# A change to a kernel

A Trainium2 kernel in raw Bass. Each change is traced through the code before it is run; then its result is given, and at the end why.

## The inputs

From the reference program:

~~~python
kernel_name = 'mk_adj_resnorm_d1_adj_r2_1f7e69'
_drawn_inputs = setup_inputs
def setup_inputs(seed: int=0):
    np.random.seed(seed)
    _w = jnp.asarray
    def _rec_inputs():
        import jax
        import jax.numpy as jnp
        _gk = jax.random.key(seed)
        x = -0.0001071 + 1.001 * jax.random.normal(jax.random.fold_in(_gk, 1), (8, 1500, 64), jnp.float32)
        _w = (1.0 + jnp.arange(1500, dtype=jnp.float32)) ** (-0.5)
        _w = _w / _w.mean()
        _pij = jnp.clip(0.0106667 * _w[:, None] * _w[None, :], 0.0, 1.0)
        _a = jax.random.uniform(jax.random.fold_in(_gk, 2), (8, 1500, 1500)) < _pij
        _af = _a.astype(jnp.float32)
        adj = _af
        return (x, adj)
    x, adj = _rec_inputs()
    def _L0_gnn_setup():
        import jax, jax.numpy as jnp
        import numpy as np
        B, N, F = (2, 1500, 64)
        H, OUT, ATT = (4, 16, 16)
        DENSITY = 0.01
        key = jax.random.key(seed)
        ks = jax.random.split(key, 6)
        h = jax.random.normal(ks[0], (B, N, F), dtype=jnp.float32)
        a = (jax.random.uniform(ks[1], (B, N, N)) < DENSITY).astype(jnp.float32)
        glorot = lambda k, shape: jax.random.uniform(k, shape, jnp.float32, -1.0, 1.0) * jnp.sqrt(6.0 / (shape[-2] + shape[-1]))
        kernel = glorot(ks[2], (H, F, OUT))
        attention_kernel = glorot(ks[3], (H, F, ATT))
        attention_kernel_2 = glorot(ks[4], (H, F, ATT))
        bias = jax.random.normal(ks[5], (1, 1, H, OUT), dtype=jnp.float32) * 0.01
        return {'h': h, 'a': a, 'kernel': kernel, 'attention_kernel': attention_kernel, 'attention_kernel_2': attention_kernel_2, 'bias': bias}
    _L0_gnn_all = _L0_gnn_setup()
    _L0_gnn_in = {k: v for k, v in _L0_gnn_all.items() if k in ('kernel', 'attention_kernel', 'attention_kernel_2', 'bias')}
    del _L0_gnn_all
    return {'x': x, 'adj': adj, 'L0_gnn_kernel': _L0_gnn_in['kernel'], 'L0_gnn_attention_kernel': _L0_gnn_in['attention_kernel'], 'L0_gnn_attention_kernel_2': _L0_gnn_in['attention_kernel_2'], 'L0_gnn_bias': _L0_gnn_in['bias']}
def setup_inputs(seed=0):
    import zlib
    import numpy as np
    out = dict(_drawn_inputs(seed))
    spreads = {}
    factors = {'L0_gnn_bias': 7.56}
    for name, (base, spread) in spreads.items():
        noise = np.random.default_rng([zlib.crc32(name.encode()), seed]).standard_normal(out[name].shape)
        drawn = base * np.exp(spread * noise) if base else spread * noise
        out[name] = jnp.asarray(drawn.astype(out[name].dtype))
    for name, factor in factors.items():
        out[name] = (out[name] * factor).astype(out[name].dtype)
    return out
~~~

## The kernel

This version passes the check below. Parts that the changes do not touch are left out, as marked.

~~~python
from contextlib import ExitStack
import concourse.bass as bass
from concourse import mybir
F32 = mybir.dt.float32
BF16 = mybir.dt.bfloat16
I16 = mybir.dt.int16
I32 = mybir.dt.int32
ALU = mybir.AluOpType
ACT = mybir.ActivationFunctionType
AX_X = mybir.AxisListType.X
P = 128
B, N, F, H, D = 8, 1500, 64, 4, 16
NT = 12
NPAD = NT * P
TAIL = N - (NT - 1) * P
SJ = 4
NS = NT // SJ
W = SJ * P
WIDTH = (W, W, N - 2 * W)
HF = H * D
OW = 32
STEP = 1
UNITS = H // STEP
SV = NT * UNITS
VB = NS * SV
GB = NS * NT
BUFS = 6 // STEP
PROBS = 4
BIG = 2.0 ** 100
GAIN = 4.0
LOW = 0.05
EPS = 1e-5
EDGE_BITS, NO_EDGE_BITS = 16512.0, -4992.0
FLOOR = 2.0 ** -40
SELF_PART = (0, 0, 1, 1, 0, 2)
OTHER_PART = (0, 1, 0, 1, 2, 0)
KR = D * len(SELF_PART)
SAFE = 60.0
ROOT_STEPS = 3
ROOT = 3 + 3 * ROOT_STEPS
NEWTON = NS + ROOT - 1
SPLITS = 6 * NS
MAXIMA = NT * H
PARTS = 7
CONSTS = 4
STACK_DMAS = 2 * len(SELF_PART)
TAIL_CUT = 80
EDGE_INCS = (16 * NS, 16 * NS, 16 * NS, 16 * (NS + 1))
TURNS = 16 * SJ
XT_ROUNDS = 2
PROJ_ROUNDS = XT_ROUNDS + NS
VALS_ROUNDS = PROJ_ROUNDS + 2
PREP_ROUNDS = VALS_ROUNDS + 2
ROUNDS = PREP_ROUNDS + NS
VALUES_LAG = 2
LIFT_LAG = 3
ORDER = (("s", 0), ("l", 0), ("s", 1), ("l", 1), ("s", 2), ("l", 2), ("s", 3), ("l", 3), ("v", 0))
PREP_AT = [36, 40, 74, 78, 82, 86, 90, 120, 124]
OUT_AT = 13
NUMER_AT = 4
FINISH_AT = (None, 16, 19, 22, 25, 28, 31, 34, 45)
ROOT_AT = 46
ROOT_EVERY = 4
_USES = [n for _, n in sorted([(v, n) for n, v in enumerate(PREP_AT)]
                              + [(SV * k + OUT_AT, -1 - k) for k in range(NS)])]
PREP_PLACE = [1 + _USES.index(k) for k in range(PREP_ROUNDS)]
OUT_PLACE = [1 + _USES.index(-1 - k) for k in range(NS)]
OUT_PLACE_LAST = [1, 2, 3]
def gat_layer(nc, x, adj, w_feat, w_self, w_other, bias, out):
    with ExitStack() as ctx:
        def sb(name, shape, dt):
            return ctx.enter_context(nc.sbuf_tensor(name, shape, dt))
        def sem(name):
            return ctx.enter_context(nc.semaphore(name))
        w_proj = sb("w_proj", [F, 2 * HF], F32)
        w_val = sb("w_val", [F, HF], F32)
        bias_rep = sb("bias_rep", [P, HF], F32)
        ident = sb("ident", [P, P], F32)
        head_sum = sb("head_sum", [P, OW], F32)
        x_sb = [sb(f"x_sb{p}", [P, NT, F], F32) for p in range(2)]
        xT = sb("xT", [F, NPAD], F32)
        proj = sb("proj", [P, NPAD], F32)
        rest = sb("rest", [P, NPAD], F32)
        parts = [sb(f"part{k}", [P, NPAD], BF16) for k in range(3)]
        self_st = [sb(f"self_st{p}", [KR + 3, H, NPAD], BF16) for p in range(2)]
        other_st = [sb(f"other_st{p}", [KR + 3, H, NPAD], BF16) for p in range(2)]
        vals = [sb(f"vals{p}", [P, NT, H, OW], F32) for p in range(2)]
        edges = [sb(f"edges{j}", [P, N], F32) for j in range(SJ)]
        mask = [sb(f"mask{j}", [P, NPAD], BF16) for j in range(SJ)]
# ... lines 90 to 108 left out
        parts_dram = nc.dram_tensor("parts_dram", (3, P, NPAD), BF16).ap()
        z = ctx.enter_context(nc.psum_tensor("z", [P, 6, 512], F32))
        numer = ctx.enter_context(nc.psum_tensor("numer", [P, 512], F32))
        misc = ctx.enter_context(nc.psum_tensor("misc", [P, 512], F32))
        weights_in = sem("weights_in")
        x_in = sem("x_in")
        edges_in = [sem(f"edges_in{j}") for j in range(SJ)]
        consts = sem("consts")
        misc_full = sem("misc_full")
        misc_free = sem("misc_free")
        splits = sem("splits")
        stacks_in = sem("stacks_in")
# ... lines 121 to 136 left out
        pads = sem("pads")
        x_pads = sem("x_pads")
        mask_pads = sem("mask_pads")
        ident_ready = sem("ident_ready")
        vals_init = sem("vals_init")
        parts_out = sem("parts_out")
# ... lines 143 to 151 left out
        shift_rows = sem("shift_rows")
        ones_rows = sem("ones_rows")
        stored = [sem(f"stored{p}") for p in range(2)]
        block = ctx.enter_context(nc.Block())
        def at(b, per, n):
            return b * per + n
        def use(b, n):
            return b * ROUNDS + (PREP_ROUNDS - 1 + n)
        def batches(batch):
            for b in range(B):
                batch(b, b % 2, first=b == 0, last=b == B - 1)
        @block.sync
        def _(sp):
            def load_x(b, buf):
                sp.dma_start(x_sb[buf][:, 0:NT - 1, :],
                             x[b, 0:(NT - 1) * P, :].rearrange("(j p) f -> p j f", p=P)).then_inc(x_in, 16)
                sp.dma_start(x_sb[buf][0:TAIL, NT - 1, :], x[b, (NT - 1) * P:N, :]).then_inc(x_in, 16)
            def load_edges(b, st, j):
                r0 = (st * SJ + j) * P
                if r0 + P <= N:
                    sp.dma_start(edges[j][:, :], adj[b, r0:r0 + P, :]).then_inc(edges_in[j], 16)
                else:
                    sp.dma_start(edges[j][0:TAIL_CUT, :], adj[b, r0:r0 + TAIL_CUT, :]).then_inc(edges_in[j], 16)
                    sp.dma_start(edges[j][TAIL_CUT:TAIL, :], adj[b, r0 + TAIL_CUT:N, :]).then_inc(edges_in[j], 16)
            def turn(par, st, j):
                rows = P if (st % NS * SJ + j + 1) * P <= N else 96
                sp.dma_start_transpose(maskT[(par + st) % 2][:, :, j * P:j * P + rows],
                                       mask[j][0:rows, :]).then_inc(mask_in, 16)
            def stack(buf, k, done, written):
                sp.wait_ge(splits, done + (NS, 4 * NS, 6 * NS)[k])
                sp.dma_start(parts_dram[k, :, :], parts[k][:, :]).then_inc(parts_out, 16)
                sp.wait_ge(parts_out, written + 16 * (k + 1))
                for g in range(len(SELF_PART)):
                    rows = slice(g * D, (g + 1) * D)
                    if SELF_PART[g] == k:
                        sp.dma_start(self_st[buf][rows, :, :],
                                     parts_dram[k, 0:HF, :].rearrange("(h d) n -> d h n", h=H)).then_inc(stacks_in, 16)
                    if OTHER_PART[g] == k:
                        sp.dma_start(other_st[buf][rows, :, :],
                                     parts_dram[k, HF:2 * HF, :].rearrange("(h d) n -> d h n", h=H)
                                     ).then_inc(stacks_in, 16)
            sp.sem_inc(stored[0], 32)
            sp.sem_inc(stored[1], 32)
            sp.wait_ge(x_pads, 2)
            load_x(0, 0)
            sp.dma_start(w_proj[:, 0:HF].rearrange("f (h d) -> f h d", h=H),
                         w_self.rearrange("h f d -> f h d")).then_inc(weights_in, 16)
            sp.dma_start(w_proj[:, HF:2 * HF].rearrange("f (h d) -> f h d", h=H),
                         w_other.rearrange("h f d -> f h d")).then_inc(weights_in, 16)
            sp.dma_start(w_val[:, :].rearrange("f (h d) -> f h d", h=H),
                         w_feat.rearrange("h f d -> f h d")).then_inc(weights_in, 16)
            sp.dma_start(bias_rep[:, :],
                         bias.rearrange("a b h d -> (a b) (h d)").broadcast_to([P, HF])).then_inc(weights_in, 16)
            for j in range(SJ):
                load_edges(0, 0, j)
            for k in range(3):
                stack(0, k, 0, 0)
            for j in range(SJ):
                sp.wait_ge(mask_made, j + 1)
                turn(0, 0, j)
                load_edges(0, 1, j)
            def large_scores(b, par):
                with sp.Fori(0, NT - 1) as t:
                    sp.wait_ge(big_read, at(b, MAXIMA, 2) + t * H)
                    sp.dma_start(rest[:, 0:N], adj[b, bass.ts(t, P), :]).then_inc(big_adj_in, 16)
                sp.wait_ge(big_read, at(b, MAXIMA, 2 + (NT - 1) * H))
                sp.dma_start(rest[0:TAIL, 0:N], adj[b, (NT - 1) * P:N, :]).then_inc(big_adj_in, 16)
                sp.wait_ge(big_parts, at(b, PARTS, PARTS))
                sp.wait_ge(shift_rows, b + 1)
                for k in range(3):
                    sp.dma_start(self_st[par][KR + k:KR + k + 1, :, :].rearrange("p h (j n) -> p (h j) n", n=P),
                                 max_part[k][:, :]).then_inc(shift_in, 16)
            def store(b, par):
                sp.wait_ge(normed, at(b, 1, 2))
                sp.dma_start(out[b, 0:(NT - 1) * P, :].rearrange("(j p) f -> p j f", p=P),
                             cent[par][:, 0:NT - 1, :]).then_inc(stored[par], 16)
                sp.dma_start(out[b, (NT - 1) * P:N, :], cent[par][0:TAIL, NT - 1, :]).then_inc(stored[par], 16)
            def batch(b, par, first=False, last=False):
                sp.wait_ge(safe_ready, at(b, 1, 1))
                small = sp.value_load(safe[par][0:1, 0:1], min_val=0, max_val=1)
                with sp.If(small == 0):
                    large_scores(b, par)
                with sp.Else():
                    sp.sem_inc(big_adj_in, 16 * NT)
                    sp.sem_inc(shift_in, 16 * 3)
                for st in range(NS):
                    if not (last and st == NS - 1):
                        for j in range(SJ):
                            if j == 0:
                                sp.wait_ge(masked, at(b, VB, st * SV))
                            sp.wait_ge(mask_made, at(b, NT, (st + 1) * SJ + j + 1))
                            turn(par, st + 1, j)
                            if st + 2 < NS:
                                load_edges(b, st + 2, j)
                            elif not last:
                                load_edges(b + 1, st + 2 - NS, j)
                    if st == 0 and not last:
                        sp.wait_ge(resid, at(b, NS, 1))
                        load_x(b + 1, 1 - par)
                    if st == 1 and not last:
                        for k in range(3):
                            stack(1 - par, k, at(b, SPLITS, SPLITS), at(b, 48, 48))
                if not first:
                    store(b - 1, 1 - par)
                if last:
                    store(b, par)
# ... lines 258 to 261 left out
        def _(pool):
            pool.sem_inc(normed, 1)
            pool.memset(ident[:, :], 0.0).then_inc(consts, 1)
            pool.wait_ge(consts, 1)
            pool.affine_select(out=ident[:, :], in_=ident[:, :], compare_op=ALU.not_equal, fill=1.0, base=0,
                               pattern=[[-1, P]], channel_multiplier=1).then_inc(ident_ready, 1)
            for j in range(SJ):
                pool.memset(mask[j][:, N:NPAD].bitcast(I16), NO_EDGE_BITS).then_inc(mask_pads, 1)
            def make_mask(b, st, j):
                i = st * SJ + j
                rows = P if (i % NT + 1) * P <= N else TAIL
                per = EDGE_INCS[j]
                pool.wait_ge(edges_in[j], at(b, per, per + 16 if st == NS else
                                             per if st == NS - 1 else 16 * (st + 1)))
                if i >= SJ:
                    pool.wait_ge(mask_in, at(b, NS * TURNS, st * TURNS))
                pool.tensor_scalar(mask[j][0:rows, 0:N].bitcast(I16), edges[j][0:rows, :],
                                   EDGE_BITS - NO_EDGE_BITS, NO_EDGE_BITS, ALU.mult, ALU.add).then_inc(mask_made, 1)
            pool.wait_ge(mask_pads, SJ)
            for j in range(SJ):
                make_mask(0, 0, j)
            pool.memset(head_sum[:, :], 1.0).then_inc(consts, 1)
            pool.wait_ge(consts, 2)
            pool.affine_select(out=head_sum[:, :], in_=head_sum[:, :], compare_op=ALU.is_ge, fill=0.0, base=0,
                               pattern=[[-D, OW]], channel_multiplier=1).then_inc(consts, 1)
            pool.wait_ge(consts, 3)
            pool.affine_select(out=head_sum[:, :], in_=head_sum[:, :], compare_op=ALU.is_ge, fill=0.0, base=D - 1,
                               pattern=[[D, OW]], channel_multiplier=-1).then_inc(consts, 1)
            pool.wait_ge(consts, CONSTS)
            for p in range(2):
                pool.memset(other_st[p][KR:KR + 3, :, :], 1.0).then_inc(ones_rows, 1)
                pool.wait_ge(ones_rows, p + 1)
            pool.memset(self_st[0][KR:KR + 3, :, :], 0.0).then_inc(shift_rows, 1)
            pool.wait_ge(shift_rows, 1)
            def split(k, n):
                cols = slice((k % NS) * W, (k % NS + 1) * W)
                step = k // NS
                if k >= NS:
                    pool.wait_ge(splits, n + k - NS + 1)
                if step in (0, 3, 5):
                    src, dst = ((proj, parts[0]), None, None, (rest, parts[1]), None, (rest, parts[2]))[step]
                    pool.tensor_scalar(dst[:, cols], src[:, cols], 1.0, 0.0, ALU.mult, ALU.add).then_inc(splits, 1)
                elif step == 1:
                    pool.tensor_tensor(rest[:, cols], proj[:, cols], parts[0][:, cols],
                                       ALU.subtract).then_inc(splits, 1)
                elif step == 4:
                    pool.tensor_tensor(rest[:, cols], rest[:, cols], parts[1][:, cols],
                                       ALU.subtract).then_inc(splits, 1)
                else:
                    pool.tensor_tensor(proj[:, cols], proj[:, cols], proj[:, cols], ALU.mult).then_inc(splits, 1)
            def center(b, par, st):
                buf = par if st >= 0 else 1 - par
                rows = cent[buf][:, st % NS * SJ:(st % NS + 1) * SJ, :]
                pool.wait_ge(mean_ready, at(b, NS, st + 1))
                if st == 0:
                    pool.wait_ge(stored[par], (b - par) * 16 + 32)
                pool.tensor_tensor(rows, yb[:, :, :], mean[:, :].unsqueeze(2).broadcast_to([P, SJ, HF]),
                                   ALU.subtract).then_inc(centered, 1)
                pool.wait_ge(centered, at(b, NS, st + 1))
                pool.tensor_tensor(sq[:, :, :], rows, rows, ALU.mult).then_inc(squared, 1)
            def scale_rows(b, par):
                pool.wait_ge(rstd_ready, at(b, 1, 1))
                pool.tensor_tensor(cent[par][:, :, :], cent[par][:, :, :],
                                   rstd[:, :].unsqueeze(2).broadcast_to([P, NT, HF]), ALU.mult).then_inc(normed, 1)
            def batch(b, par, first=False, last=False):
                for st in range(NS):
                    if not (last and st == NS - 1):
                        for j in range(SJ):
                            make_mask(b, st + 1, j)
                    if st == 0:
                        if not last:
                            pool.wait_ge(lifted, at(b, VB, 0))
                            pool.wait_ge(mask_made, at(b, NT, 2 * SJ))
                            pool.memset(self_st[1 - par][KR:KR + 3, :, :], 0.0).then_inc(shift_rows, 1)
                            pool.wait_ge(shift_rows, b + 2)
                        if not first:
                            center(b, par, -1)
                    elif st == 1:
                        if not last:
                            pool.wait_ge(parts_out, at(b, 48, 48))
                            for k in range(SPLITS):
                                if k < NS:
                                    pool.wait_ge(misc_free, use(b, PREP_PLACE[XT_ROUNDS + k]) + 1)
                                if k == 2 * NS:
                                    center(b, par, 0)
                                split(k, at(b, SPLITS, SPLITS))
                        else:
                            center(b, par, 0)
                    else:
                        if not first:
                            scale_rows(b - 1, 1 - par)
                        center(b, par, 1)
            batches(batch)
            center(B, 0, -1)
            scale_rows(B - 1, 1)
        @block.tensor
        def _(pe):
            def xT_round(buf, r, n):
                pe.wait_ge(misc_free, n)
                for k in range(3):
                    j = 6 * r + 2 * k
                    m = nc.tensor.transpose(misc[:, k * P:(k + 1) * P],
                                            x_sb[buf][:, j:j + 2, :].rearrange("p j f -> p (j f)"), ident[:, :])
                m.then_inc(misc_full, 1)
            def proj_round(r, n):
                pe.wait_ge(misc_free, n)
                nc.tensor.matmul(misc[:, 0:W], w_proj[:, :], xT[:, r * W:(r + 1) * W],
                                 start=True, stop=True).then_inc(misc_full, 1)
            def vals_round(r, n):
                pe.wait_ge(misc_free, n)
                for c in range(8 * r, min(8 * r + 8, NT)):
                    m = nc.tensor.matmul(misc[:, (c - 8 * r) * HF:(c - 8 * r + 1) * HF], xT[:, c * P:(c + 1) * P],
                                         w_val[:, :], start=True, stop=True)
                m.then_inc(misc_full, 1)
            def norms_round(r, n, split_done):
                pe.wait_ge(misc_free, n)
                if r == 0:
                    pe.wait_ge(splits, split_done - 3 * NS)
                    for k in range(NS):
                        m = nc.tensor.matmul(misc[k * OW:(k + 1) * OW, 0:W], head_sum[:, :],
                                             proj[:, k * W:(k + 1) * W], start=True, stop=True,
                                             skip_group_check=True)
                else:
                    m = nc.tensor.transpose(misc[:, 0:P], norm[:, :], ident[:, :])
                m.then_inc(misc_full, 1)
            def prep_round(buf, r, n, split_done):
                if r < XT_ROUNDS:
                    xT_round(buf, r, n)
                elif r < PROJ_ROUNDS:
                    proj_round(r - XT_ROUNDS, n)
                elif r < VALS_ROUNDS:
                    vals_round(r - PROJ_ROUNDS, n)
                else:
                    norms_round(r - VALS_ROUNDS, n, split_done)
            def out_round(n):
                pe.wait_ge(misc_free, n)
                for j in range(SJ):
                    m = nc.tensor.transpose(misc[:, j * P:(j + 1) * P], o_sb[:, j * P:(j + 1) * P], ident[:, :])
                m.then_inc(misc_full, 1)
            pe.wait_ge(ident_ready, 1)
            pe.wait_ge(x_in, 32)
            for r in range(PREP_ROUNDS):
                if r == XT_ROUNDS:
                    pe.wait_ge(weights_in, 64)
                if r == VALS_ROUNDS:
                    pe.wait_ge(consts, CONSTS)
                    pe.wait_ge(pads, 3)
                prep_round(0, r, r + 1, SPLITS)
            def scores(v, par, i, start):
                st, c, h = v // SV, v // UNITS % NT, v % UNITS * STEP + i
                rows = slice(0, KR if start else KR + 3)
                return nc.tensor.matmul(z[:, v % BUFS * STEP + i, 0:WIDTH[st]], other_st[par][rows, h, c * P:(c + 1) * P],
                                        self_st[par][rows, h, st * W:st * W + WIDTH[st]], start=start, stop=not start,
                                        skip_group_check=True)
            def score(v, b, par):
                pe.wait_ge(expd, at(b, VB, v + 1))
                for i in range(STEP):
                    m = scores(v, par, i, True)
                m.then_inc(scored, 1)
            def lift(v, b, par):
                pe.wait_ge(masked, at(b, VB, v + 1))
                for i in range(STEP):
                    m = scores(v, par, i, False)
                m.then_inc(lifted, 1)
# ... lines 426 to 444 left out
            def large_scores(b, par):
                pe.wait_ge(expd, at(b, VB, BUFS))
                with pe.Fori(0, NT) as t:
                    large_tile(b, par, t, t * H)
                pe.wait_ge(big_parts, at(b, PARTS, 3))
                nc.tensor.transpose(z[:, 0, 0:P], row_max[:, :], ident[:, :]).then_inc(big_turned, 1)
                pe.wait_ge(big_parts, at(b, PARTS, PARTS))
            def lift_before(v, b, par):
                if v >= LIFT_LAG:
                    lift(v - LIFT_LAG, b, par)
                elif b:
                    lift(VB + v - LIFT_LAG, b - 1, 1 - par)
            def batch(b, par, first=False, last=False):
                pe.wait_ge(stacks_in, at(b, 16 * STACK_DMAS, 16 * STACK_DMAS))
                pe.wait_ge(safe_ready, at(b, 1, 1))
                small = pe.value_load(safe[par][0:1, 0:1], min_val=0, max_val=1)
                with pe.If(small == 0):
                    for v in range(LIFT_LAG):
                        lift_before(v, b, par)
                    large_scores(b, par)
                    pe.wait_ge(shift_in, at(b, 16 * 3, 16 * 3))
                    for v in range(LIFT_LAG):
                        score(v, b, par)
                with pe.Else():
                    pe.sem_inc(big_scored, MAXIMA)
                    pe.sem_inc(big_turned, 1)
                    for v in range(LIFT_LAG):
                        score(v, b, par)
                        lift_before(v, b, par)
                pe.wait_ge(shift_rows, b + 1)
                pe.wait_ge(ones_rows, 2)
                for n in range(GB):
                    for op, i in ORDER:
                        v, g = n * UNITS + i, n - VALUES_LAG
                        if op == "s":
                            if v >= LIFT_LAG:
                                score(v, b, par)
                            if v in PREP_AT and not last:
                                r = PREP_AT.index(v)
                                if r == 0:
                                    pe.wait_ge(x_in, at(b, 32, 64))
                                prep_round(1 - par, r, use(b, PREP_PLACE[r]), at(b, SPLITS, 2 * SPLITS))
                            if v % SV == OUT_AT and not (first and v == OUT_AT):
                                k = v // SV
                                pe.wait_ge(numer_free, at(b, NS, k + 1))
                                out_round(use(b, (OUT_PLACE_LAST if last else OUT_PLACE)[k]))
                        elif op == "l":
                            if v >= LIFT_LAG:
                                lift_before(v, b, par)
                        elif g >= 0:
                            values(g, b, par)
                        elif not first:
                            values(GB + g, b - 1, 1 - par)
# ... lines 498 to 504 left out
        @block.scalar
        def _(act):
            act.sem_inc(expd, BUFS)
            act.sem_inc(misc_free, 1)
            act.sem_inc(numer_free, 1)
            def take(buf, r, n):
                act.wait_ge(misc_full, n)
                if r < XT_ROUNDS:
                    for k in range(2):
                        m = nc.scalar.copy(
                            xT[:, 6 * P * r:6 * P * (r + 1)].rearrange("f (j k n) -> f j k n", k=2, n=P)[:, :, k, :],
                            misc[k * F:(k + 1) * F, 0:3 * P].rearrange("f (j n) -> f j n", n=P))
                    m.then_inc(misc_free, 1)
                elif r < PROJ_ROUNDS:
                    s0 = (r - XT_ROUNDS) * W
                    nc.scalar.copy(proj[:, s0:s0 + W], misc[:, 0:W]).then_inc(misc_free, 1)
                else:
                    c0 = 8 * (r - PROJ_ROUNDS)
                    c1 = min(c0 + 8, NT)
                    nc.scalar.copy(vals[buf][:, c0:c1, :, 0:D],
                                   misc[:, 0:(c1 - c0) * HF].rearrange("p (c h d) -> p c h d", c=c1 - c0, h=H)
                                   ).then_inc(misc_free, 1)
            def numer_out(b, st):
                act.wait_ge(pv_done, at(b, GB, (st + 1) * NT + PROBS))
                nc.scalar.copy(o_sb[:, :], numer[:, 0:W]).then_inc(numer_free, 1)
            for r in range(VALS_ROUNDS):
                if r == PROJ_ROUNDS:
                    act.wait_ge(vals_init, 4)
                take(0, r, r + 1)
            def batch(b, par, first=False, last=False):
                for v in range(VB):
                    st, g = v // SV, v // UNITS
                    act.wait_ge(lifted, at(b, VB, v + 1))
                    if v % UNITS == 0:
                        act.wait_ge(pv_done, at(b, GB, g + 1))
                    nc.scalar.activation(probs[:, g % PROBS, v % UNITS * STEP:(v % UNITS + 1) * STEP, 0:WIDTH[st]],
                                         z[:, v % BUFS * STEP:(v % BUFS + 1) * STEP, 0:WIDTH[st]], ACT.Exp, scale=LOW
                                         ).then_inc(expd, 1)
                    if v % SV == NUMER_AT and not (first and st == 0):
                        numer_out(b, st - 1)
                    if v + LIFT_LAG in PREP_AT[:VALS_ROUNDS] and not last:
                        n = PREP_AT.index(v + LIFT_LAG)
                        take(1 - par, n, use(b, PREP_PLACE[n]))
            batches(batch)
            numer_out(B, -1)
        @block.vector
        def _(dve):
# ... lines 552 to 556 left out
            for p in range(2):
                dve.memset(vals[p][:, :, :, :], 0.0).then_inc(vals_init, 1)
                dve.wait_ge(vals_init, 2 * p + 1)
                dve.memset(vals[p][:, :, :, D:D + 1], 1.0).then_inc(vals_init, 1)
            for m in (norm, row_max, row_tmp):
                dve.memset(m[:, :], 0.0).then_inc(pads, 1)
            def split(k):
                cols = slice((k % NS) * W, (k % NS + 1) * W)
                step = k // NS
                if k >= NS:
                    dve.wait_ge(splits, k - NS + 1)
                if step in (0, 3, 5):
                    src, dst = ((proj, parts[0]), None, None, (rest, parts[1]), None, (rest, parts[2]))[step]
                    if step == 0:
                        dve.wait_ge(misc_free, XT_ROUNDS + k + 2)
                    nc.vector.tensor_copy(dst[:, cols], src[:, cols]).then_inc(splits, 1)
                elif step == 1:
                    nc.vector.tensor_tensor(rest[:, cols], proj[:, cols], parts[0][:, cols],
                                            ALU.subtract).then_inc(splits, 1)
                elif step == 4:
                    nc.vector.tensor_tensor(rest[:, cols], rest[:, cols], parts[1][:, cols],
                                            ALU.subtract).then_inc(splits, 1)
                else:
                    nc.vector.tensor_tensor(proj[:, cols], proj[:, cols], proj[:, cols], ALU.mult).then_inc(splits, 1)
            def norms(buf, r, n, flags):
                dve.wait_ge(misc_full, n)
                if r == 0:
                    nc.vector.reduce_max(norm[0:NS * OW, 0:1], misc[0:NS * OW, 0:W], axis=AX_X).then_inc(misc_free, 1)
                else:
                    nc.vector.reduce_max(flag_f[0:1, 0:2 * H],
                                         misc[0:1, 0:NS * OW].rearrange("p (k c) -> p c k", c=OW)[:, 0:2 * H, :],
                                         axis=AX_X).then_inc(misc_free, 1)
                    dve.wait_ge(misc_free, n + 1)
                    nc.vector.reduce_max(flag_f[0:1, 2 * H:2 * H + 2],
                                         flag_f[0:1, 0:2 * H].rearrange("p (k h) -> p k h", h=H),
                                         axis=AX_X).then_inc(flag, 1)
                    dve.wait_ge(flag, flags + 1)
                    nc.vector.tensor_tensor(flag_f[0:1, 2 * H + 2:2 * H + 3], flag_f[0:1, 2 * H:2 * H + 1],
                                            flag_f[0:1, 2 * H + 1:2 * H + 2], ALU.mult).then_inc(flag, 1)
                    dve.wait_ge(flag, flags + 2)
                    nc.vector.tensor_scalar(flag_f[0:1, 2 * H + 3:2 * H + 4], flag_f[0:1, 2 * H + 2:2 * H + 3],
                                            1.0 / 16, SAFE * SAFE, ALU.mult, ALU.is_le).then_inc(flag, 1)
                    dve.wait_ge(flag, flags + 3)
                    nc.vector.tensor_copy(safe[buf][0:1, 0:1], flag_f[0:1, 2 * H + 3:2 * H + 4]).then_inc(safe_ready, 1)
# ... lines 601 to 681 left out
            def inverse_root(step, b):
# ... lines 683 to 693 left out
                elif step % 3 == 0:
                    nc.vector.tensor_tensor(t, y, y, ALU.mult).then_inc(newton, 1)
                elif step % 3 == 1:
                    nc.vector.scalar_tensor_tensor(t, t, -0.5, v, ALU.mult, ALU.mult).then_inc(newton, 1)
                else:
                    nc.vector.scalar_tensor_tensor(y, t, 1.5, y, ALU.add, ALU.mult
                                                   ).then_inc(rstd_ready if step == ROOT - 1 else newton, 1)
            for k in range(SPLITS):
                split(k)
            for r in range(2):
                norms(0, r, VALS_ROUNDS + r + 1, 0)
            def batch(b, par, first=False, last=False):
                dve.wait_ge(safe_ready, at(b, 1, 1))
                small = dve.value_load(safe[par][0:1, 0:1], min_val=0, max_val=1)
                with dve.If(small == 0):
                    large_scores(b)
                with dve.Else():
                    dve.sem_inc(big_read, MAXIMA)
                    dve.sem_inc(big_max, MAXIMA + NT)
                    dve.sem_inc(big_parts, PARTS)
                for v in range(VB):
                    relu_mask(v, b, par)
                    if v - LIFT_LAG in PREP_AT[VALS_ROUNDS:] and not last:
                        n = PREP_AT.index(v - LIFT_LAG)
                        norms(1 - par, n - VALS_ROUNDS, use(b, PREP_PLACE[n]), at(b, 3, 3))
                    k = v // SV
                    if v % SV in FINISH_AT and not (first and k == 0):
                        finish(FINISH_AT.index(v % SV), k - 1, b, par,
                               use(b, (OUT_PLACE_LAST if last else OUT_PLACE)[k]))
                    if v - ROOT_AT in range(0, ROOT_EVERY * ROOT, ROOT_EVERY) and not first:
                        inverse_root((v - ROOT_AT) // ROOT_EVERY, b - 1)
# ... lines 725 to 729 left out
_INS = ["x", "adj", "L0_gnn_kernel", "L0_gnn_attention_kernel", "L0_gnn_attention_kernel_2", "L0_gnn_bias"]
def kernel(**inputs):
# ... lines 732 to 737 left out
    for name in _INS:
        a = _np.ascontiguousarray(inputs[name])
        arrays[f"in_{name}"] = a
        args.append(nc.dram_tensor(f"in_{name}", a.shape, _mybir.dt.from_np(a.dtype), kind="ExternalInput").ap())
    out = nc.dram_tensor("out", (B, N, F), F32, kind="ExternalOutput").ap()
# ... lines 743 to 746 left out
~~~

## The check

Each version is built for the chip and then run in the instruction-level simulator with its race detector on. The run must end, and the outputs must be finite and agree with the reference within bounds. A version can fail by a data race, a semaphore race, a deadlock, NaN or inf, wrong values, a read of memory that it has not written, or a refusal by the build. The simulator fills memory that was never written with NaN and refuses most reads of bytes that still belong to an earlier tile.

## Change 1, to the kernel above

~~~diff
--- before.py
+++ after.py
@@ -1,3 +1,4 @@
+import struct
 from contextlib import ExitStack
 import concourse.bass as bass
 from concourse import mybir
@@ -32,6 +33,7 @@
 EPS = 1e-5
 EDGE_BITS, NO_EDGE_BITS = 16512.0, -4992.0
 FLOOR = 2.0 ** -40
+ONES = struct.unpack("f", struct.pack("I", 0x3F803F80))[0]
 SELF_PART = (0, 0, 1, 1, 0, 2)
 OTHER_PART = (0, 1, 0, 1, 2, 0)
 KR = D * len(SELF_PART)
@@ -39,6 +41,7 @@
 ROOT_STEPS = 3
 ROOT = 3 + 3 * ROOT_STEPS
 NEWTON = NS + ROOT - 1
+WARM_UP = 12
 SPLITS = 6 * NS
 MAXIMA = NT * H
 PARTS = 7
@@ -111,6 +114,12 @@
         numer = ctx.enter_context(nc.psum_tensor("numer", [P, 512], F32))
         misc = ctx.enter_context(nc.psum_tensor("misc", [P, 512], F32))
         weights_in = sem("weights_in")
+        bias_in = sem("bias_in")
+        first_full = sem("first_full")
+        first_taken = sem("first_taken")
+        first_rest = sem("first_rest")
+        first_squares = sem("first_squares")
+        first_part = [sem(f"first_part{k}") for k in range(3)]
         x_in = sem("x_in")
         edges_in = [sem(f"edges_in{j}") for j in range(SJ)]
         consts = sem("consts")
@@ -194,21 +203,13 @@
             sp.sem_inc(stored[1], 32)
             sp.wait_ge(x_pads, 2)
             load_x(0, 0)
-            sp.dma_start(w_proj[:, 0:HF].rearrange("f (h d) -> f h d", h=H),
-                         w_self.rearrange("h f d -> f h d")).then_inc(weights_in, 16)
-            sp.dma_start(w_proj[:, HF:2 * HF].rearrange("f (h d) -> f h d", h=H),
-                         w_other.rearrange("h f d -> f h d")).then_inc(weights_in, 16)
-            sp.dma_start(w_val[:, :].rearrange("f (h d) -> f h d", h=H),
-                         w_feat.rearrange("h f d -> f h d")).then_inc(weights_in, 16)
-            sp.dma_start(bias_rep[:, :],
-                         bias.rearrange("a b h d -> (a b) (h d)").broadcast_to([P, HF])).then_inc(weights_in, 16)
             for j in range(SJ):
                 load_edges(0, 0, j)
-            for k in range(3):
-                stack(0, k, 0, 0)
             for j in range(SJ):
                 sp.wait_ge(mask_made, j + 1)
                 turn(0, 0, j)
+            sp.wait_ge(stacks_in, 16 * STACK_DMAS)
+            for j in range(SJ):
                 load_edges(0, 1, j)
             def large_scores(b, par):
                 with sp.Fori(0, NT - 1) as t:
@@ -265,8 +266,6 @@
             pool.wait_ge(consts, 1)
             pool.affine_select(out=ident[:, :], in_=ident[:, :], compare_op=ALU.not_equal, fill=1.0, base=0,
                                pattern=[[-1, P]], channel_multiplier=1).then_inc(ident_ready, 1)
-            for j in range(SJ):
-                pool.memset(mask[j][:, N:NPAD].bitcast(I16), NO_EDGE_BITS).then_inc(mask_pads, 1)
             def make_mask(b, st, j):
                 i = st * SJ + j
                 rows = P if (i % NT + 1) * P <= N else TAIL
@@ -277,9 +276,11 @@
                     pool.wait_ge(mask_in, at(b, NS * TURNS, st * TURNS))
                 pool.tensor_scalar(mask[j][0:rows, 0:N].bitcast(I16), edges[j][0:rows, :],
                                    EDGE_BITS - NO_EDGE_BITS, NO_EDGE_BITS, ALU.mult, ALU.add).then_inc(mask_made, 1)
-            pool.wait_ge(mask_pads, SJ)
-            for j in range(SJ):
-                make_mask(0, 0, j)
+            pool.wait_ge(ident_ready, 1)
+            pool.memset(other_st[0][KR:KR + 3, :, :].bitcast(F32), ONES).then_inc(ones_rows, 1)
+            pool.wait_ge(ones_rows, 1)
+            pool.memset(self_st[0][KR:KR + 3, :, :].bitcast(F32), 0.0).then_inc(shift_rows, 1)
+            pool.wait_ge(shift_rows, 1)
             pool.memset(head_sum[:, :], 1.0).then_inc(consts, 1)
             pool.wait_ge(consts, 2)
             pool.affine_select(out=head_sum[:, :], in_=head_sum[:, :], compare_op=ALU.is_ge, fill=0.0, base=0,
@@ -287,12 +288,11 @@
             pool.wait_ge(consts, 3)
             pool.affine_select(out=head_sum[:, :], in_=head_sum[:, :], compare_op=ALU.is_ge, fill=0.0, base=D - 1,
                                pattern=[[D, OW]], channel_multiplier=-1).then_inc(consts, 1)
-            pool.wait_ge(consts, CONSTS)
-            for p in range(2):
-                pool.memset(other_st[p][KR:KR + 3, :, :], 1.0).then_inc(ones_rows, 1)
-                pool.wait_ge(ones_rows, p + 1)
-            pool.memset(self_st[0][KR:KR + 3, :, :], 0.0).then_inc(shift_rows, 1)
-            pool.wait_ge(shift_rows, 1)
+            for j in range(SJ):
+                pool.memset(mask[j][:, N:NPAD].bitcast(I16), NO_EDGE_BITS).then_inc(mask_pads, 1)
+            pool.wait_ge(mask_pads, SJ)
+            for j in range(SJ):
+                make_mask(0, 0, j)
             def split(k, n):
                 cols = slice((k % NS) * W, (k % NS + 1) * W)
                 step = k // NS
@@ -332,8 +332,11 @@
                         if not last:
                             pool.wait_ge(lifted, at(b, VB, 0))
                             pool.wait_ge(mask_made, at(b, NT, 2 * SJ))
-                            pool.memset(self_st[1 - par][KR:KR + 3, :, :], 0.0).then_inc(shift_rows, 1)
+                            pool.memset(self_st[1 - par][KR:KR + 3, :, :].bitcast(F32), 0.0).then_inc(shift_rows, 1)
                             pool.wait_ge(shift_rows, b + 2)
+                            if first:
+                                pool.memset(other_st[1][KR:KR + 3, :, :].bitcast(F32), ONES).then_inc(ones_rows, 1)
+                                pool.wait_ge(ones_rows, 2)
                         if not first:
                             center(b, par, -1)
                     elif st == 1:
@@ -356,27 +359,27 @@
             scale_rows(B - 1, 1)
         @block.tensor
         def _(pe):
-            def xT_round(buf, r, n):
-                pe.wait_ge(misc_free, n)
+            def turn_x(dst, buf, r):
                 for k in range(3):
                     j = 6 * r + 2 * k
-                    m = nc.tensor.transpose(misc[:, k * P:(k + 1) * P],
+                    m = nc.tensor.transpose(dst[:, k * P:(k + 1) * P],
                                             x_sb[buf][:, j:j + 2, :].rearrange("p j f -> p (j f)"), ident[:, :])
-                m.then_inc(misc_full, 1)
-            def proj_round(r, n):
-                pe.wait_ge(misc_free, n)
-                nc.tensor.matmul(misc[:, 0:W], w_proj[:, :], xT[:, r * W:(r + 1) * W],
-                                 start=True, stop=True).then_inc(misc_full, 1)
-            def vals_round(r, n):
-                pe.wait_ge(misc_free, n)
+                return m
+            def project(dst, r):
+                return nc.tensor.matmul(dst[:, 0:W], w_proj[:, :], xT[:, r * W:(r + 1) * W], start=True, stop=True,
+                                        skip_group_check=True)
+            def value_rows(dst, r):
                 for c in range(8 * r, min(8 * r + 8, NT)):
-                    m = nc.tensor.matmul(misc[:, (c - 8 * r) * HF:(c - 8 * r + 1) * HF], xT[:, c * P:(c + 1) * P],
-                                         w_val[:, :], start=True, stop=True)
-                m.then_inc(misc_full, 1)
+                    m = nc.tensor.matmul(dst[:, (c - 8 * r) * HF:(c - 8 * r + 1) * HF], xT[:, c * P:(c + 1) * P],
+                                         w_val[:, :], start=True, stop=True, skip_group_check=True)
+                return m
             def norms_round(r, n, split_done):
                 pe.wait_ge(misc_free, n)
                 if r == 0:
-                    pe.wait_ge(splits, split_done - 3 * NS)
+                    if split_done:
+                        pe.wait_ge(splits, split_done - 3 * NS)
+                    else:
+                        pe.wait_ge(first_squares, NS)
                     for k in range(NS):
                         m = nc.tensor.matmul(misc[k * OW:(k + 1) * OW, 0:W], head_sum[:, :],
                                              proj[:, k * W:(k + 1) * W], start=True, stop=True,
@@ -385,28 +388,40 @@
                     m = nc.tensor.transpose(misc[:, 0:P], norm[:, :], ident[:, :])
                 m.then_inc(misc_full, 1)
             def prep_round(buf, r, n, split_done):
+                if r >= VALS_ROUNDS:
+                    norms_round(r - VALS_ROUNDS, n, split_done)
+                    return
+                pe.wait_ge(misc_free, n)
                 if r < XT_ROUNDS:
-                    xT_round(buf, r, n)
+                    m = turn_x(misc, buf, r)
                 elif r < PROJ_ROUNDS:
-                    proj_round(r - XT_ROUNDS, n)
-                elif r < VALS_ROUNDS:
-                    vals_round(r - PROJ_ROUNDS, n)
+                    m = project(misc, r - XT_ROUNDS)
                 else:
-                    norms_round(r - VALS_ROUNDS, n, split_done)
+                    m = value_rows(misc, r - PROJ_ROUNDS)
+                m.then_inc(misc_full, 1)
             def out_round(n):
                 pe.wait_ge(misc_free, n)
                 for j in range(SJ):
                     m = nc.tensor.transpose(misc[:, j * P:(j + 1) * P], o_sb[:, j * P:(j + 1) * P], ident[:, :])
                 m.then_inc(misc_full, 1)
+            pe.sem_inc(misc_full, VALS_ROUNDS)
             pe.wait_ge(ident_ready, 1)
+            for k in range(WARM_UP):
+                nc.tensor.transpose(misc[:, 0:P], ident[:, :], ident[:, :])
             pe.wait_ge(x_in, 32)
-            for r in range(PREP_ROUNDS):
-                if r == XT_ROUNDS:
-                    pe.wait_ge(weights_in, 64)
-                if r == VALS_ROUNDS:
-                    pe.wait_ge(consts, CONSTS)
-                    pe.wait_ge(pads, 3)
-                prep_round(0, r, r + 1, SPLITS)
+            for r in range(XT_ROUNDS):
+                turn_x(z[:, r, :], 0, r).then_inc(first_full, 1)
+            pe.wait_ge(weights_in, 48)
+            for r in range(NS):
+                pe.wait_ge(first_taken, min(r + 1, XT_ROUNDS))
+                project(z[:, 2 + r, :], r).then_inc(first_full, 1)
+            for r in range(2):
+                value_rows(z[:, (5, 0)[r], :], r).then_inc(first_full, 1)
+            pe.wait_ge(consts, CONSTS)
+            pe.wait_ge(pads, 3)
+            for r in range(2):
+                norms_round(r, VALS_ROUNDS + r + 1, 0)
+            pe.wait_ge(first_taken, XT_ROUNDS + 2)
             def scores(v, par, i, start):
                 st, c, h = v // SV, v // UNITS % NT, v % UNITS * STEP + i
                 rows = slice(0, KR if start else KR + 3)
@@ -472,7 +487,7 @@
                         score(v, b, par)
                         lift_before(v, b, par)
                 pe.wait_ge(shift_rows, b + 1)
-                pe.wait_ge(ones_rows, 2)
+                pe.wait_ge(ones_rows, 1 if first else 2)
                 for n in range(GB):
                     for op, i in ORDER:
                         v, g = n * UNITS + i, n - VALUES_LAG
@@ -505,32 +520,69 @@
         @block.scalar
         def _(act):
             act.sem_inc(expd, BUFS)
-            act.sem_inc(misc_free, 1)
+            act.sem_inc(misc_free, 1 + VALS_ROUNDS)
             act.sem_inc(numer_free, 1)
+            act.dma_start(w_proj[:, 0:HF].rearrange("f (h d) -> f h d", h=H),
+                          w_self.rearrange("h f d -> f h d")).then_inc(weights_in, 16)
+            act.dma_start(w_proj[:, HF:2 * HF].rearrange("f (h d) -> f h d", h=H),
+                          w_other.rearrange("h f d -> f h d")).then_inc(weights_in, 16)
+            act.dma_start(w_val[:, :].rearrange("f (h d) -> f h d", h=H),
+                          w_feat.rearrange("h f d -> f h d")).then_inc(weights_in, 16)
+            act.dma_start(bias_rep[:, :],
+                          bias.rearrange("a b h d -> (a b) (h d)").broadcast_to([P, HF])).then_inc(bias_in, 16)
+            def take_xT(src, r):
+                for k in range(2):
+                    m = nc.scalar.copy(
+                        xT[:, 6 * P * r:6 * P * (r + 1)].rearrange("f (j k n) -> f j k n", k=2, n=P)[:, :, k, :],
+                        src[k * F:(k + 1) * F, 0:3 * P].rearrange("f (j n) -> f j n", n=P))
+                return m
+            def take_values(src, buf, r):
+                c0, c1 = 8 * r, min(8 * r + 8, NT)
+                return nc.scalar.copy(vals[buf][:, c0:c1, :, 0:D],
+                                      src[:, 0:(c1 - c0) * HF].rearrange("p (c h d) -> p c h d", c=c1 - c0, h=H))
             def take(buf, r, n):
                 act.wait_ge(misc_full, n)
                 if r < XT_ROUNDS:
-                    for k in range(2):
-                        m = nc.scalar.copy(
-                            xT[:, 6 * P * r:6 * P * (r + 1)].rearrange("f (j k n) -> f j k n", k=2, n=P)[:, :, k, :],
-                            misc[k * F:(k + 1) * F, 0:3 * P].rearrange("f (j n) -> f j n", n=P))
-                    m.then_inc(misc_free, 1)
+                    m = take_xT(misc, r)
                 elif r < PROJ_ROUNDS:
                     s0 = (r - XT_ROUNDS) * W
-                    nc.scalar.copy(proj[:, s0:s0 + W], misc[:, 0:W]).then_inc(misc_free, 1)
+                    m = nc.scalar.copy(proj[:, s0:s0 + W], misc[:, 0:W])
                 else:
-                    c0 = 8 * (r - PROJ_ROUNDS)
-                    c1 = min(c0 + 8, NT)
-                    nc.scalar.copy(vals[buf][:, c0:c1, :, 0:D],
-                                   misc[:, 0:(c1 - c0) * HF].rearrange("p (c h d) -> p c h d", c=c1 - c0, h=H)
-                                   ).then_inc(misc_free, 1)
+                    m = take_values(misc, buf, r - PROJ_ROUNDS)
+                m.then_inc(misc_free, 1)
             def numer_out(b, st):
                 act.wait_ge(pv_done, at(b, GB, (st + 1) * NT + PROBS))
                 nc.scalar.copy(o_sb[:, :], numer[:, 0:W]).then_inc(numer_free, 1)
-            for r in range(VALS_ROUNDS):
-                if r == PROJ_ROUNDS:
-                    act.wait_ge(vals_init, 4)
-                take(0, r, r + 1)
+            def first_stack(k):
+                act.wait_ge(parts_out, 16 * (k + 1))
+                for g in range(len(SELF_PART)):
+                    rows = slice(g * D, (g + 1) * D)
+                    if SELF_PART[g] == k:
+                        act.dma_start(self_st[0][rows, :, :],
+                                      parts_dram[k, 0:HF, :].rearrange("(h d) n -> d h n", h=H)).then_inc(stacks_in, 16)
+                    if OTHER_PART[g] == k:
+                        act.dma_start(other_st[0][rows, :, :],
+                                      parts_dram[k, HF:2 * HF, :].rearrange("(h d) n -> d h n", h=H)
+                                      ).then_inc(stacks_in, 16)
+            for r in range(XT_ROUNDS):
+                act.wait_ge(first_full, r + 1)
+                take_xT(z[:, r, :], r).then_inc(first_taken, 1)
+            for r in range(NS):
+                act.wait_ge(first_full, XT_ROUNDS + r + 1)
+                nc.scalar.copy(parts[0][:, r * W:(r + 1) * W], z[:, 2 + r, 0:W]).then_inc(first_part[0], 1)
+            act.wait_ge(first_part[0], NS)
+            act.dma_start(parts_dram[0, :, :], parts[0][:, :]).then_inc(parts_out, 16)
+            for r in range(NS):
+                nc.scalar.activation(proj[:, r * W:(r + 1) * W], z[:, 2 + r, 0:W], ACT.Square).then_inc(first_squares, 1)
+            act.wait_ge(vals_init, 4)
+            for r in range(2):
+                act.wait_ge(first_full, PROJ_ROUNDS + r + 1)
+                take_values(z[:, (5, 0)[r], :], 0, r).then_inc(first_taken, 1)
+            first_stack(0)
+            for k in (1, 2):
+                act.wait_ge(first_part[k], NS)
+                act.dma_start(parts_dram[k, :, :], parts[k][:, :]).then_inc(parts_out, 16)
+                first_stack(k)
             def batch(b, par, first=False, last=False):
                 for v in range(VB):
                     st, g = v // SV, v // UNITS
@@ -560,24 +612,6 @@
                 dve.memset(vals[p][:, :, :, D:D + 1], 1.0).then_inc(vals_init, 1)
             for m in (norm, row_max, row_tmp):
                 dve.memset(m[:, :], 0.0).then_inc(pads, 1)
-            def split(k):
-                cols = slice((k % NS) * W, (k % NS + 1) * W)
-                step = k // NS
-                if k >= NS:
-                    dve.wait_ge(splits, k - NS + 1)
-                if step in (0, 3, 5):
-                    src, dst = ((proj, parts[0]), None, None, (rest, parts[1]), None, (rest, parts[2]))[step]
-                    if step == 0:
-                        dve.wait_ge(misc_free, XT_ROUNDS + k + 2)
-                    nc.vector.tensor_copy(dst[:, cols], src[:, cols]).then_inc(splits, 1)
-                elif step == 1:
-                    nc.vector.tensor_tensor(rest[:, cols], proj[:, cols], parts[0][:, cols],
-                                            ALU.subtract).then_inc(splits, 1)
-                elif step == 4:
-                    nc.vector.tensor_tensor(rest[:, cols], rest[:, cols], parts[1][:, cols],
-                                            ALU.subtract).then_inc(splits, 1)
-                else:
-                    nc.vector.tensor_tensor(proj[:, cols], proj[:, cols], proj[:, cols], ALU.mult).then_inc(splits, 1)
             def norms(buf, r, n, flags):
                 dve.wait_ge(misc_full, n)
                 if r == 0:
@@ -698,10 +732,25 @@
                 else:
                     nc.vector.scalar_tensor_tensor(y, t, 1.5, y, ALU.add, ALU.mult
                                                    ).then_inc(rstd_ready if step == ROOT - 1 else newton, 1)
-            for k in range(SPLITS):
-                split(k)
+            for r in range(NS):
+                cols = slice(r * W, (r + 1) * W)
+                dve.wait_ge(first_part[0], r + 1)
+                nc.vector.tensor_tensor(rest[:, cols], z[:, 2 + r, 0:W], parts[0][:, cols],
+                                        ALU.subtract).then_inc(first_rest, 1)
+            for r in range(NS):
+                cols = slice(r * W, (r + 1) * W)
+                dve.wait_ge(first_rest, r + 1)
+                nc.vector.tensor_copy(parts[1][:, cols], rest[:, cols]).then_inc(first_part[1], 1)
+            for r in range(NS):
+                cols = slice(r * W, (r + 1) * W)
+                dve.wait_ge(first_part[1], r + 1)
+                nc.vector.tensor_tensor(parts[2][:, cols], rest[:, cols], parts[1][:, cols],
+                                        ALU.subtract).then_inc(first_part[2], 1)
+            dve.wait_ge(first_part[2], NS)
+            dve.sem_inc(splits, SPLITS)
             for r in range(2):
                 norms(0, r, VALS_ROUNDS + r + 1, 0)
+            dve.wait_ge(bias_in, 16)
             def batch(b, par, first=False, last=False):
                 dve.wait_ge(safe_ready, at(b, 1, 1))
                 small = dve.value_load(safe[par][0:1, 0:1], min_val=0, max_val=1)
~~~

### Trace

1. The hunks in order.
- Constants: `ONES` (bits 0x3F803F80) and `WARM_UP = 12`.
- Semaphores: `bias_in`, `first_full`, `first_taken`, `first_rest`, `first_squares`, `first_part[0..2]`.
- SP: weight loads and first stacks leave; `load_edges(0, 1, j)` now follows a wait for `stacks_in` 192.
- Pool: `ones_rows`, `shift_rows` and `head_sum` come before the mask pads; memsets use an F32 view; `other_st[1]` is filled inside batch 0.
- PE: helpers take a destination; 12 transposes go to `misc`; first preparation uses z banks 0 to 5; the ones wait is 1 in batch 0.
- ACT: four input DMAs, first copies, squares, DRAM writes and stacks.
- DVE: `split` is replaced by three loops, plus `sem_inc(splits, SPLITS)` and a bias wait.

2. Do the `misc` counts still meet? The round constants are 2, 5, 7, 9 and 12. PE adds 7 to `misc_full`; ACT adds 8 to `misc_free`. `norms_round(0, 8, 0)` waits for `misc_free` 8, and only ACT can have incremented then. Its matmul makes `misc_full` 8, DVE's reduction makes `misc_free` 9, PE transposes for `misc_full` 9, and DVE makes 10. In batch 0, place 1 belongs to `OUT_AT = 13`, skipped for the first batch. Preparation at 36 has place 2, so `use(0, 2) = 10`, matching both counts. After the last of the nine rounds `misc_free` is 19, and the following uses continue one by one. The counts close.

3. Can `first_full` and `first_taken` lock? PE writes z banks 0 and 1, giving `first_full` 1 and 2. ACT waits for 1 and 2, fills `xT` columns 0:768 and 768:1536, and gives `first_taken` 1 and 2. Projection 0 reads columns 0:512 after 1; projection 1 reads 512:1024 after 2; projection 2 reads 1024:1536 after 2. These write banks 2, 3 and 4 and raise `first_full` to 3, 4 and 5. Value round 0 fills bank 5 with 8*64 = 512 columns; round 1 fills bank 0 with 256, giving 6 and 7. Bank 0's old reader is covered by `first_taken` 2. ACT's last waits are 6 and 7. No PE wait in this part needs a later ACT action, so there is no cycle.

4. Do the weights arrive? ACT issues both halves of `w_proj` and `w_val`, together 48. PE waits for `weights_in` 48, the full sum of all three, so completion order is irrelevant. The bias is separate; DVE ends its preparation with `dve.wait_ge(bias_in, 16)`. The body of `finish` is left out, but this wait stands before every DVE batch.

5. Bank reads deserve a closer trace. ACT copies banks 2, 3, 4 into `parts[0]`, then squares 2, 3, 4 into `proj`. DVE waits for `first_part[0]` 1, 2, 3 and subtracts from the same banks. No semaphore makes Square on bank 2 follow DVE's read of bank 2. Both only read z, and their destinations are `proj` and `rest`, so no byte has an unordered write. The Trainium skill's PSUM page says that even two engines reading one bank and quadrant simultaneously collide. Would they overlap here? A 512-column ACT copy takes about 613 ns and a DVE subtract from PSUM about 650 to 700 ns. With the first copy done at 0, DVE reads bank 2 until about 0.7 us, bank 3 until 1.4 and bank 4 until 2.1. ACT finishes copying at 1.2, waits, starts the DMA, squares bank 2 at about 1.3 to 1.9 and bank 3 until 2.5. Those intervals use different banks. DVE's vals memsets come before, but PE has the x and weight loads to wait for, so DVE should be idle in time. The order is by timing only; this stays a residual risk, not a demonstrated race.

6. Are the split parts right? `parts[0]` is the BF16 copy; `rest` is PSUM minus it, in F32. DVE then waits for each `first_rest`, makes `parts[1]`, waits for each `first_part[1]`, and writes `rest - parts[1]` directly as BF16 `parts[2]`. That equals the former steps 4 and 5. The subtraction has one PSUM input, which is legal. `proj` holds the squares, after `first_part[0]` is complete; PE reads it after `first_squares` 3. `Square` needs no previous value of `proj`, and DVE takes the original projection from z.

7. The stacks: ACT waits for `first_part[0]` 3, writes DRAM, then in `first_stack(0)` waits for `parts_out` 16. The next DRAM write is issued only afterwards, so 16, 32 and 48 each have one meaning. The stack DMAs number 6, 4 and 2, or 12; 12*16 is the 192 PE waits for. The last stack implies `first_part[2]` 3, hence all DVE reads of z are finished. PE also waits for `first_taken` 4, whose ACT instructions follow the squares on a strict FIFO. Score v=0 into bank 0 and v=2 into bank 2 are therefore safe, and `vals[0]` is complete before `values`.

8. Does replacing splits with one increment create a semaphore race? DVE waits for `first_part[2]` 3 and then adds 18. Pool's first batch-1 split waits for `parts_out` 48 and for a `misc_free` level from batch-0 preparation. PE reaches that preparation only after `safe_ready` 1, produced by DVE after the 18. Thus Pool's increments cannot precede it. Its k=3 wait is 19, k=17 is 33, and SP begins with 21. Batch-1 norms use 36-9 = 27. `rest` cannot be overwritten early: Pool writes it after 19.

9. Do moved Pool writes reach their readers? `KR = 96`, so the memsets touch partitions 96:99, disjoint from stack rows 0:96. NPAD 1536 is even, so the F32 view has 768 words per head; each 0x3F803F80 gives two BF16 ones. Batch 0 waits for `ones_rows` 1, which is `other_st[0]`. `other_st[1]` follows `ones_rows` 1 and raises it to 2; batch 1 waits for 2. `consts` still reaches 4 through ident memset, head memset and two selects. The removed consts wait had no later Pool reader.

10. Masks and SP: pads finish at `mask_pads` 4, then masks raise `mask_made` 1 to 4. SP turns them, waits for 192, and reloads each edge buffer. Pool's next masks wait for edges 32 and `mask_in` 64. The stack path involves ACT, PE, DVE and early Pool constants, none waiting for those later edge loads, so there is no cycle. SP's batch-1 `parts_dram` writes follow the completed first stack reads by that same wait.

11. Do the warm-up transposes disturb `misc`? They read `ident` after `ident_ready` 1 and write columns 0:128. Norm matmuls follow on PE with `start=True`; the DVE reader waits for `misc_full` 8. PE matmuls complete in order, so the old writes are behind that increment.

12. Weighing: counts, values and memory lifetimes close. `relu_mask`, `values`, `large_scores`, `large_tile`, `finish`, `inverse_root` and `kernel` are partly left out and are not used as evidence of a fault. The riskiest new access is ACT's Square beside DVE's subtraction on banks 2 to 4; the computed intervals separate them, while later PE writes are closed by `stacks_in` 192 and `first_taken` 4. The forecast is a pass, with a bank conflict as the leading alternative.

Verdict before the run: it passes the check (chance of passing: 82 in 100).

### Result

The version failed with a data race.

~~~text
PsumBankConflict: PSUM bank conflict (core 0): Activation READ(z) and the earlier DVE READ(z) both use PSUM bank 2, partitions 0-31, and nothing orders them: the earlier instruction is DVE instruction #10 and engine Activation is only synchronized with DVE instructions through #2.
Prior Instruction I-11714 : DVE TensorTensor wait:S[first_part0]>=1 out=[dt.float32@rest_set:[[1536, 128], [1, 512]]] in=[dt.float32@z_set+1024:[[3072, 128], [1, 512]], dt.bfloat16@part0_set:[[1536, 128], [1, 512]]] op=AluOpType.subtract  update:S[first_rest]++1
Current Instruction I-8918 : ACT Activation out=[dt.float32@proj_set:[[1536, 128], [1, 512]]] in=[dt.float32@z_set+1024:[[3072, 128], [1, 512]], 0, 1, 0] func=ActivationFunctionType.Square  update:S[first_squares]++1
~~~

## Trying a fix

Step 5 found this: the message's Activation is Square on bank 2, z_set+1024, and DVE #10 is the `first_rest` subtract. Activation knows DVE only through #2. Waiting for `first_rest` r + 1 before Square r orders banks 2, 3 and 4.

~~~diff
--- before.py
+++ after.py
@@ -574,4 +574,5 @@
             act.dma_start(parts_dram[0, :, :], parts[0][:, :]).then_inc(parts_out, 16)
             for r in range(NS):
+                act.wait_ge(first_rest, r + 1)
                 nc.scalar.activation(proj[:, r * W:(r + 1) * W], z[:, 2 + r, 0:W], ACT.Square).then_inc(first_squares, 1)
             act.wait_ge(vals_init, 4)
~~~

Each Square now starts after the subtract of its own bank has completed. DVE's three subtracts need only `first_part[0]` 1 to 3, which ACT has already raised, so the new waits close no cycle. No count changes, and the copies already precede the subtracts. The remaining risk is a second fault hidden behind this one, in the moved first-preparation code or a left-out body. Chance of passing: 88 in 100.

The patched version passed the check.

The pass confirms that a wait on `first_rest` per bank orders the reads; the patched version was not run on a chip. It cures the fault: each square now follows the subtract of its own bank, and the ACT work queued behind the squares, the value copies and `first_stack(0)` among it, stands behind these waits too. The forecast's "need only `first_part[0]` 1 to 3" is too narrow: in queue order the subtracts also stand behind DVE's `vals` memsets and their `vals_init` waits, and behind the left-out lines that open DVE's block.

## Why change 1 failed

The Trainium skill's PSUM page decides the case: two engines on one bank and quadrant need an order, reads against reads included. A chip that overlaps them raises `PSUM_COLLISION` and mostly gives the readers wrong data; whether these two would overlap there was not run. Before the change only ACT read each projection in `misc`, and DVE's `split` worked from `proj` in SBUF.

The trace in hindsight. Step 5 had the pair and the rule, then let estimated durations stand in for an order: "The order is by timing only; this stays a residual risk". It also assumed that DVE is idle when the first copy ends. The check fails unordered pairs, and `act.wait_ge(first_part[0], NS)` waits only for ACT's own copies. The missing wait was visible in the printed code, so the finding should have been the verdict.

Step 2 miscounts. `misc_free` is not 19 after the nine preparation rounds of batch 0: the output rounds at v = 61 and v = 109 lie among them, so places 2 to 12 are eleven uses and 10 becomes 21. That agrees with `use(1, 1)` = 21, so the counts still close.

To carry over. When a change makes a second engine read or write a PSUM bank, look for a semaphore that orders the two accesses wherever they share a bank and quadrant. A wait met by the engine's own increments, or an estimate of durations, does not order them.
